# A change to a kernel

A Trainium2 kernel in Tile for eight cores. Each change is traced through the code before it is run; then its result is given, and at the end why.

## The inputs

From the reference program:

~~~python
kernel_name = 'mk_seq_postln_d1_jaxref_r8_f17f9a'
~~~

The reference program's inputs, by name, type and shape, before any split over the cores:

~~~text
L0_attn_x: bfloat16 [1, 1024, 512]
L0_attn_wq: bfloat16 [512, 4096]
L0_attn_wk: bfloat16 [512, 1024]
L0_attn_wv: bfloat16 [512, 1024]
L0_attn_wo: bfloat16 [4096, 512]
L0_ffn_ln_w: bfloat16 [512]
L0_ffn_gate_w: bfloat16 [1792, 512]
L0_ffn_up_w: bfloat16 [1792, 512]
L0_ffn_down_w: bfloat16 [512, 1792]
~~~

## The kernel

This version passes the check below. Parts that the changes do not touch are left out, as marked.

~~~python
import numpy as np
import ml_dtypes
import concourse.bass as bass
from concourse import mybir
from concourse.libnrt import PhysicalAddress, get_dma_mask_from_physical
BF = mybir.dt.bfloat16
F32 = mybir.dt.float32
ALU = mybir.AluOpType
ACTF = mybir.ActivationFunctionType
ET = mybir.EngineType
T, HID, HD, NH = 1024, 512, 128, 4
GROUPS = [list(range(8))]
IT = 112
RMS_EPS = 1e-5
LN_EPS = 1e-5
SCALE = float(1.0 / np.sqrt(HD))
GROUP_ROWS = (((1, 4), (4, 8)), ((1, 8),))
RL_LO, RL_HI = float(np.exp(-60.0)), float(np.exp(40.0))
T0 = (5, 0)
NT = (3, 5)
M = (48, 80)
def input_shard_spec():
    c = ("core_a", "core_b", "hbm")
    return {
        "L0_attn_wq": (None, c),
        "L0_attn_wk": (None, c),
        "L0_attn_wv": (None, c),
        "L0_ffn_ln_w": (c,),
        "L0_ffn_gate_w": (None, c),
        "L0_ffn_up_w": (None, c),
        "L0_ffn_down_w": (None, c),
    }
def _rank0(arm):
    k = int(arm) % 128
    for dst in range(k - k % 8, k - k % 8 + 8):
        pa = PhysicalAddress.from_phys(dst, node_id=arm.node_id_4)
        if pa.to_logical() == arm.logical - arm.logical % 8:
            return pa, get_dma_mask_from_physical(k, dst)
def _rope_tables():
    THETA, FACTOR, HI_FF, LO_FF, ORIG_MAX = (500000.0, 8.0, 4.0, 1.0, 1024)
# ... lines 41 to 53 left out
def kernel(tc, ins, outs):
# ... lines 55 to 69 left out
    ):
        warm = wp.tile([128, 512], BF, name="warm")
        nc.vector.memset(warm[:], 0.0)
        warm2 = wp.tile([128, 1], BF, name="warm2")
        ident_t = wp.tile([128, 128], BF, name="ident")
        ident = ident_t[:]
        mask_t = wp.tile([128, 128], BF, name="mask")
        mask = mask_t[:]
        x_sb = wp.tile([128, 2880], BF, name="x_sb")
        xs = x_sb[:, 0:2048].rearrange("p (t h) -> p t h", t=4)
        xo = wp.tile([128, 256], BF, name="xo")
        xoT = wp.tile([128, 2, 128], BF, name="xoT")
        wq = wp.tile([128, 4, 512], BF, name="wq")
        wk = wp.tile([128, 4, 128], BF, name="wk")
        wv = wp.tile([128, 4, 128], BF, name="wv")
        wo = wp.tile([128, 32, 512], BF, name="wo")
        tabs = wp.tile([128, 2, T], BF, name="tabs")
        gw = wp.tile([128, 7, 128], BF, name="gw")
        uw = wp.tile([128, 7, 128], BF, name="uw", tag="gu")
        dw = wp.tile([128, 4, 2 * IT], BF, name="dw")
        lnw = wp.tile([128, 1], BF, name="lnw")
        xres = [wp.tile([80, HID], BF, name=f"xres{c}") for c in range(2)]
        z0 = wp.tile([80, HID], BF, name="z0")
        nx0 = wp.tile([128, HID], BF, name="nx0")
        aoT0 = wp.tile([128, 4, 80], BF, name="aoT0")
        nc.gpsimd.memset(ident, 1.0)
        nc.gpsimd.affine_select(
            ident, ident, pattern=[[1, 128]], compare_op=ALU.is_equal, fill=0.0, base=0, channel_multiplier=-1
        )
        nc.gpsimd.memset(mask, 1.0)
        nc.gpsimd.affine_select(
            mask, mask, pattern=[[1, 128]], compare_op=ALU.is_ge, fill=0.0, base=0, channel_multiplier=-1
        )
        slab = wp.tile([128, 2, 7, 128], BF, name="slab")
        wall = wp.tile([128, 8, 1792], BF, name="wall")
        dwall = wp.tile([128, 7, 1024], BF, name="dwall")
        send = [wp.tile([128, NT[c], NH, 128], BF, name=f"send{c}") for c in (0, 1)]
        recv_t = [wp.tile([(128, 80)[c], 8, HID], BF, name=f"recv{c}") for c in (0, 1)]
        recv = [recv_t[c][0 : M[c]] for c in (0, 1)]
        nc.vector.memset(recv_t[0][:], 0.0)
        res = [wp.tile([M[c], HID], BF, name=f"res{c}") for c in range(2)]
        gat_t = wp.tile([128, 7, HID], BF, name="gat")
        gat = [gat_t[80:128], gat_t[0:80]]
        cnt = wp.tile([1, 16], BF, name="cnt")
        cnts = wp.tile([1, 8, 16], BF, name="cnts")
        rls = wp.tile([128, NH, 8], F32, name="rls")
        bad = wp.tile([128, 32], F32, name="bad")
        badc = wp.tile([128, 1], BF, name="badc")
        ones = wp.tile([128, 80], BF, name="ones")
        flag_f = wp.tile([1, 1], F32, name="flag_f")
        flag = wp.tile([1, 1], mybir.dt.int32, name="flag")
        nc.gpsimd.memset(ones[:], 1.0)
        nc.gpsimd.memset(cnt[:], 0.0)
        eps = wp.tile([80, 1], F32, name="eps")
        nc.gpsimd.memset(eps[:], LN_EPS)
        mhalf = wp.tile([80, 1], F32, name="mhalf")
        nc.gpsimd.memset(mhalf[:], -0.5)
        lnwc = wp.tile([128, 1], F32, name="lnwc")
        v1 = wp.tile([128, 8, 129], BF, name="v1")
        nc.gpsimd.memset(v1[:, :, 128:129], 1.0)
        xTa = wp.tile([128, 4, 512], BF, name="xTa")
        xTb = wp.tile([128, 8, 256], BF, name="xTb")
        xTbv = xTb[:].rearrange("p (t a) (j c) -> p t a j c", a=2, j=2)
        kq = wp.tile([128, 1 + NH, T], BF, name="kq")
        aTv = lambda v: v.rearrange("p (k m) -> p k m", k=8)
        xaf, xbf = xTa[:].rearrange("p a b -> p (a b)"), xTb[:].rearrange("p a b -> p (a b)")
        aT = [
            [aTv(xbf[:, 384 * g : 384 * g + 384]) for g in range(4)],
            [aTv(xaf[:, 640 * g : 640 * g + 640]) for g in range(3)] + [aTv(x_sb[:, 2240:2880])],
        ]
        hTs = [x_sb[:, 1120 * c : 1120 * c + 1120].rearrange("p (n m) -> p n m", n=14) for c in (0, 1)]
        dwp = gw[:].rearrange("p a b -> p (a b)").rearrange("p (k n i) -> p k n i", k=4, n=14)
        shared = [xTb[:], wall[:], dwall[:], cnts[:], gat[0], gat[1]] + recv
        cx = {}
        with (
            tc.collective(replica_groups=GROUPS, shared_outs=shared, sems=9) as cc,
            tc.manual_schedule(engines={ET.PE, ET.SP, ET.Activation}),
        ):
            cx["cc"], cx["sems"] = cc, cc.sems
            xv = x[0].rearrange("(t p) h -> p t h", p=128)
            tabv = tab[:, :].rearrange("p (c t) -> p c t", c=2)
            def load_x(eng, t, n=1):
                eng.dma_start(out=xs[:, t : t + n, :], in_=xv[:, t : t + n, :])
            load_x(nc.sync, 0)
            load_x(nc.scalar, 1)
            load_x(nc.sync, 2)
            load_x(nc.scalar, 3)
            def load_w(eng, wt, key, n0, n1):
                eng.dma_start(
                    out=wt[:].rearrange("p (a j) n -> p a j n", a=2)[:, :, :, n0:n1],
                    in_=ins[key].rearrange("(a p j) n -> p a j n", a=2, j=2)[:, :, :, n0:n1],
                )
# ... lines 162 to 169 left out
            for a in range(2):
                nc.scalar.dma_start(
                    out=wq[:, 2 * a : 2 * a + 2].rearrange("p j n -> p (j n)"),
                    in_=ins["L0_attn_wq"].rearrange("(a p j) n -> a p (j n)", a=2, j=2)[a],
                )
            nc.sync.dma_start(out=tabs[:, :, 0:512], in_=tabv[:, :, 0:512])
            load_w(nc.sync, wv, "L0_attn_wv", 0, 128)
            nc.sync.dma_start(out=tabs[:, :, 512:1024], in_=tabv[:, :, 512:1024])
            def zeros():
                for t in (xres[0], z0, nx0, aoT0):
                    nc.gpsimd.memset(t[:], 0.0)
            def zero_gat():
                for arm in tc.SwitchCoreId([ET.Pool]):
                    if arm.logical % 8:
                        nc.gpsimd.memset(gat_t[:], 0.0)
            def load_gu():
                for b in range(2):
                    nc.sync.dma_start(
                        out=lnw[64 * b : 64 * b + 64, :], in_=ins["L0_ffn_ln_w"].rearrange("(p o) -> p o", o=1)
                    )
                nc.gpsimd.tensor_scalar_mul(lnwc[:], lnw[:], float((1.0 + RMS_EPS) ** -0.5))
                for wt, key in ((gw, "L0_ffn_gate_w"), (uw, "L0_ffn_up_w")):
                    nc.sync.dma_start(
                        out=wt[:].rearrange("p j c -> p (j c)"),
                        in_=ins[key].rearrange("(p n) h -> p (n h)", p=128),
                    )
            def load_dw():
                nc.sync.dma_start(out=dw[:], in_=ins["L0_ffn_down_w"].rearrange("(k p) n -> p k n", p=128))
            def load_rest():
                xr = x[0].rearrange("(m r) h -> m r h", r=8)
                for c in (1, 0):
                    nc.sync.dma_start(
                        out=xres[c][0 : M[c]],
                        in_=xr[16 * T0[c] : 16 * T0[c] + M[c], bass.ds(pid, 1), :].rearrange("m r h -> m (r h)"),
                    )
                wov = ins["L0_attn_wo"].rearrange("(k p) n -> p k n", p=128)
                nc.sync.dma_start(out=wo[:], in_=wov)
            nc.scalar.activation(warm2[:], warm[:, 0:1], ACTF.Exp)
            pw = ps_m.tile([128, 512], F32, name="psm")
# ... lines 209 to 211 left out
            def xtr(t):
                pool, name = ((ps_s, "pss"), (ps_m, "psm"))[t // 2]
                pt = pool.tile([128, 4, 128], BF, name=name)
                for k in range(4):
                    c = 256 * (k // 2)
                    nc.tensor.transpose(pt[:, k, :], xs[:, t, c + k % 2 : c + 256 : 2], ident)
                nc.vector.tensor_copy(xTa[:, :, bass.ts(t, 128)], pt[:])
            def share_x():
                pt = ps_s.tile([128, 2, 128], BF, name="pss")
                for j in range(2):
                    nc.tensor.transpose(pt[:, j, :], xo[:, j:256:2], ident)
                nc.scalar.copy(xoT[:], pt[:])
                nc.scalar.copy(lnw[:], xoT[:, 0, 0:1])
                cc, sem = cx["cc"], cx["sems"][7]
                inc = cc.remote_dma_broadcast_einops(
                    xTb[:], xoT[:].rearrange("p j c -> p (j c)"), remote_sem=sem, repeat="R p f -> S p R f"
                )
                cc.wait_inc(sem, inc, acquire=[xTb[:]])
            def proj_rope(units, psum, pool_t1=False, defer=False, own=False):
                pool, name = psum
                raw, t1, t2 = (
                    tp.tile([128, 1, 512], BF, name=n + "o", bufs=1) if own else tp.tile([128, 2, 512], BF, name=n)
                    for n in ("raw", "t1", "t2")
                )
                for b, (ii, hf) in enumerate(units):
                    ps = pool.tile([128, 512], F32, name=name)
# ... lines 238 to 255 left out
                    def rest(b=b, ii=ii, hf=hf, sin=sin):
                        nc.vector.tensor_mul(t2[0:64, b], raw[64:128, b], sin[64:128])
                        nc.vector.tensor_mul(t2[64:128, b], raw[0:64, b], sin[0:64])
                        nc.vector.tensor_add(kq[:, ii, bass.ts(hf, 512)], t1[:, b], t2[:, b])
# ... lines 260 to 262 left out
            def vproj(g, psum):
                pv = psum[0].tile([128, 4, 128], F32, name=psum[1])
                for t in range(4):
                    for k in range(4):
                        nc.tensor.matmul(
                            pv[:, t, :], xTbv[:, t, k // 2, k % 2, :] if g else xTa[:, k, bass.ts(t, 128)], wv[:, k, :], start=k == 0, stop=k == 3
                        )
                nc.scalar.copy(v1[:, 4 * g : 4 * g + 4, 0:128], pv[:])
            def slab_gu(wi, wt):
                pt = ps_m.tile([128, 7, 128], BF, name="psm")
                for j in range(7):
                    nc.tensor.transpose(pt[:, j, :], wt[:, j, :], ident)
                nc.vector.tensor_scalar(slab[:, wi], pt[:], lnwc[:], None, op0=ALU.mult)
            def permute_d():
                nc.vector.tensor_copy(dwp.rearrange("p k n i -> p k i n"), dw[:].rearrange("p k (i n) -> p k i n", n=14))
            def slab_d():
                dslab = wp.tile([IT, 1024], BF, name="dslab", tag="gu")
                pt = ps_m.tile([IT, 2, 512], BF, name="psm")
                for a in range(2):
                    for k in range(4):
                        nc.tensor.transpose(
                            pt[:, a, bass.ts(k, 128)],
                            dwp[:, k, 7 * a : 7 * a + 7, :].rearrange("p n i -> p (n i)"), ident,
                        )
                nc.vector.tensor_copy(dslab[:], pt[:].rearrange("p a b -> p (a b)"))
                return dslab
            def gather(dst, src, sem):
                cc = cx["cc"]
                inc = cc.remote_dma_broadcast_einops(
                    dst, src.rearrange_multi_partition("(n i) c -> n i c", i=16), remote_sem=sem,
                    repeat="R n i c -> S (R i) n c",
                )
                cc.wait_inc(sem, inc, acquire=[dst])
            PLAN = {
                1: (
# ... lines 298 to 311 left out
            def s_group(c, h, g):
                if g == 0:
                    st[c, h] = dict(P=pp.tile([128, 2816], BF, name="P"), at={}, tot=0)
                d = st[c, h]
                blocks, diag = PLAN[c][g]
                ps = ps_s.tile([128, 2, 512], F32, name="pss")
                n0 = sum(b[4] for b in blocks if b[0] == 0)
                n1 = sum(b[4] for b in blocks if b[0] == 1)
                for bank, o, j, t, n in blocks:
                    nc.tensor.matmul(
                        ps[:, bank, 128 * o : 128 * (o + n)], kq[:, 0, bass.ts(j, 128)],
                        kq[:, 1 + h, 128 * t : 128 * (t + n)], start=True, stop=True,
                    )
                    for i in range(n):
                        d["at"][j, t + i] = d["tot"] + 128 * (n0 * bank + o + i)
                dst = d["P"][:, d["tot"] : d["tot"] + 128 * (n0 + n1)]
                if n0 == n1:
                    dst, src = dst.rearrange("p (b q) -> p b q", b=2), ps[:, :, 0 : 128 * n0]
                else:
                    src = ps[:].rearrange("p a b -> p (a b)")[:, 0 : 128 * (n0 + n1)]
                nc.scalar.activation(dst, src, ACTF.Exp, scale=SCALE)
                if diag:
                    o, step, n = diag
                    o = d["tot"] + 128 * o
                    blk = d["P"][:, o : o + 128 * step * n].rearrange("p (b q) -> p b q", b=n)[:, :, 0:128]
                    nc.vector.tensor_mul(blk, blk, mask.unsqueeze(1).to_broadcast([128, n, 128]))
                d["tot"] += 128 * (n0 + n1)
            def av(c, h, ts, psum=(ps_o, "pso")):
                d = st[c, h]
                n, t0 = len(ts), ts[0]
                po = psum[0].tile([128, 3, 129], F32, name=psum[1])
                for i, ti in enumerate(ts):
                    t = T0[c] + ti
                    for j in range(t + 1):
                        o = d["at"][j, t]
                        nc.tensor.matmul(po[:, i, :], d["P"][:, o : o + 128], v1[:, j, :], start=j == 0, stop=j == t)
                rl = rls[:, h, T0[c] + t0 : T0[c] + t0 + n]
                nc.vector.reciprocal(rl, po[:, 0:n, 128])
                nc.vector.tensor_mul(
                    send[c][:, t0 : t0 + n, h, :], po[:, 0:n, 0:128], rl.unsqueeze(2).to_broadcast([128, n, 128])
                )
            def exchange(c):
                cc, sem = cx["cc"], cx["sems"][1 + c]
                inc = cc.remote_dma_broadcast_einops(
                    recv[c], send[c][:].rearrange("p t h d -> p t (h d)"), remote_sem=sem,
                    rearrange="R (a S) t c -> S (t a) R c",
                )
                cc.wait_inc(sem, inc, acquire=[recv[c]])
            def ln_stats(halves, m):
                s6 = tp.tile([80, 2, 6], F32, name="s6")
                for i in range(2):
                    nc.vector.bn_stats(s6[0:m, i], halves[i])
                mv = tp.tile([80, 2], F32, name="mv")
                nc.vector.bn_aggr(mv[0:m], s6[0:m])
                return mv
            def ln_scale(mv, m, rms, pool_nb=False):
                rs = tp.tile([80, 1], F32, name=f"rs{rms}")
                eps = LN_EPS * RMS_EPS / (1.0 + RMS_EPS) if rms else LN_EPS
                vv = tp.tile([80, 1], F32, name=f"vv{rms}")
                nc.vector.tensor_scalar_add(vv[0:m], mv[0:m, 1:2], eps)
                nc.gpsimd.tensor_tensor(rs[0:m], vv[0:m], mhalf[0:m], op=ALU.pow)
                nb = tp.tile([80, 1], F32, name=f"nb{rms}")
                if pool_nb:
                    nc.gpsimd.tensor_scalar(nb[0:m], rs[0:m], mv[0:m, 0:1], -1.0, op0=ALU.mult, op1=ALU.mult)
                else:
                    nc.vector.scalar_tensor_tensor(
                        nb[0:m], rs[0:m], -1.0, mv[0:m, 0:1], op0=ALU.mult, op1=ALU.mult
                    )
                return rs, nb
            def ln_apply(dst, halves, mv, rs, nb, m, both, perm=False):
                for i in (1, 0):
                    d, src = dst[:, bass.ts(i, 256)], halves[i]
                    if perm:
                        d = dst.rearrange("m (k x) -> m k x", k=4)[:, :, 64 * i : 64 * i + 64]
                        d = d.rearrange("m k (r i) -> m k r i", r=4)
                        src = src.rearrange("m (r k i) -> m k r i", k=4, r=4)
                    if i == 0 and both:
                        nc.vector.tensor_scalar(d, src, mv[0:m, 0:1], rs[0:m], op0=ALU.subtract, op1=ALU.mult)
                    else:
                        nc.scalar.activation(d, src, ACTF.Identity, scale=rs[0:m], bias=nb[0:m])
            fs = [{}, {}]
            def tr(c, g, psum=(ps_m, "psm"), copy=nc.vector.tensor_copy):
                m = M[c]
                pt = psum[0].tile([128, 8, m], BF, name=psum[1])
                for i in range(8):
                    k = 8 * g + i
                    nc.tensor.transpose(
                        pt[:, i, :], recv_t[c][:, k // 4, bass.ts(k % 4, 128)], ident[0 : (128, 80)[c], 0:m]
                    )
                copy(aT[c][g], pt[:])
            def oproj(c, g, part=False, ks=range(8)):
                m = M[c]
                if g == 0 and "py" not in fs[c]:
                    fs[c]["py"] = ps_m.tile([128, 4, 128], F32, name="psm")
                    for hc in range(4):
                        nc.tensor.matmul(
                            fs[c]["py"][:, hc, 0:m], xres[c][:, bass.ts(hc, 128)], ident[0:80, 0:m], start=hc == 0,
                            stop=False, skip_group_check=True,
                        )
                    if part:
                        return
                py = fs[c]["py"]
                for k in [8 * g + k for k in ks]:
                    for hc in range(4):
                        nc.tensor.matmul(
                            py[:, hc, 0:m], wo[:, k, bass.ts(hc, 128)], aT[c][g][:, k % 8, :], start=False,
                            stop=k == 31 and hc == 3, skip_group_check=True,
                        )
                if g == 3:
                    yT = aoT0 if c == 0 else tp.tile([128, 4, 80], BF, name="aoT", bufs=1)
                    for b in (0, 2) if c == 1 else (0,):
                        e = b + 2 if c == 1 else 4
                        nc.vector.tensor_copy(yT[:, b:e, 0:m], py[:, b:e, 0:m])
                    fs[c]["aoT"] = yT
            def transpose_rows(halves, yT, m):
                for i in range(len(halves)):
                    for b in range(2):
                        nc.tensor.matmul(
                            halves[i][:, bass.ts(b, 128)], yT[:, 2 * i + b, 0:m], ident, start=b == 0, stop=b == 1,
                            skip_group_check=True,
                        )
            def resid(c):
                m = M[c]
                tiles = [ps_o.tile([128, 256], F32, name="pso")[:] for i in range(2)]
                transpose_rows([t[0:80] for t in tiles], fs[c]["aoT"], 80)
                halves = [t[0:m] for t in tiles]
                mv = ln_stats(halves, m)
                fs[c].update(halves=halves, mv=mv)
                scale(c, "rms")
            def scale(c, what):
                fs[c][what] = ln_scale(fs[c]["mv"], M[c], int(what == "rms"), True)
            def apply(c, what):
                m, f = M[c], fs[c]
                t = {"z": z0, "nx": nx0}[what] if c == 0 else tp.tile([80, HID], BF, name=what, bufs=1)
                rs, nb = f["rms" if what == "nx" else "ln"]
                ln_apply(t[0:m], f["halves"], f["mv"], rs, nb, m, what == "nx", what == "nx")
                f[what] = t
            def nxtr(c):
                m = M[c]
                K = (128, 80)[c]
                pt = ps_m.tile([128, 4, 128], BF, name="psm")
                for k in range(4):
                    nc.tensor.transpose(pt[:, k, 0:m], fs[c]["nx"][0:K, bass.ts(k, 128)], ident[0:K, 0:m])
                nxT = tp.tile([128, 4, 80], BF, name="nxT")
                nc.vector.tensor_copy(nxT[:, :, 0:m], pt[:, :, 0:m])
                fs[c]["nxT"] = nxT
                fs[c]["hT"] = hTs[c]
            def gateup(c, q):
                m = M[c]
                n = min(4, 14 - 4 * q)
                nxT, hT = fs[c]["nxT"], fs[c]["hT"]
                if c == 1:
                    pg_t = ps_s.tile([128, 2, 512], F32, name="pss")
                else:
                    pool, name = ((ps_s, "pss"), (ps_o, "pso"))[q // 2]
                    pg_t = pool.tile([128, 2, 192], F32, name=name)
                for i in range(n):
                    for w in range(2):
                        for k in range(4):
                            b, o = (4 * q + i) % 2, 896 * w + 128 * ((4 * q + i) // 2)
                            nc.tensor.matmul(
                                pg_t[:, w, i * m : i * m + m], wall[:, 4 * b + k, o : o + 128], nxT[:, k, 0:m],
                                start=k == 0, stop=k == 3,
                            )
                g, u = pg_t[:, 0, 0 : n * m], pg_t[:, 1, 0 : n * m]
                th = tp.tile([128, 320], F32, name="th", bufs=4)
                nc.scalar.activation(th[:, 0 : n * m], g, ACTF.Silu)
                nc.vector.tensor_mul(
                    hT[:, 4 * q : 4 * q + n, 0:m],
                    th[:, 0 : n * m].rearrange("p (a b) -> p a b", a=n),
                    u.rearrange("p (a b) -> p a b", a=n),
                )
            def down(c, f, ns=range(14), hcs=None):
                m = M[c]
                cols = range(4) if f is None else (2 * f, 2 * f + 1)
                hcs = hcs or cols
                if ns[0] == 0:
                    pool, name = (ps_o, "pso") if hcs == (3,) else ((ps_s, "pss"), (ps_m, "psm"))[c]
                    pd_t = pool.tile([128, 4, 128], F32, name=name)
                    fs[c].setdefault(("pd", f), {}).update({hc: pd_t[:, i, 0:m] for i, hc in enumerate(hcs)})
                    fs[c]["pd_t", f] = pd_t
                    for hc in hcs:
                        nc.tensor.matmul(
                            fs[c]["pd", f][hc], fs[c]["z"][0:80, bass.ts(hc, 128)], ident[0:80, 0:m],
                            start=hc == hcs[0], stop=False, skip_group_check=True,
                        )
                pd = fs[c]["pd", f]
                for n in ns:
                    for hc in hcs:
                        o = 512 * (n // 7) + 128 * hc
                        nc.tensor.matmul(
                            pd[hc], dwall[:, n % 7, o : o + 128], fs[c]["hT"][:, n, 0:m],
                            start=False, stop=n == 13 and (f == 1 or hc == cols[-1]), skip_group_check=True,
                        )
                if ns[-1] == 13:
                    if ("yT", f) not in fs[c] or hcs[0] == cols[0]:
                        fs[c]["yT", f] = tp.tile(
                            [128, len(cols), 80 if f is None else m], BF, name="yT" if f is None else f"yT{f}", bufs=1
                        )
                    yT = fs[c]["yT", f]
                    if f == 1:
                        nc.vector.tensor_copy(yT[:, hcs[0] - 2, 0:m], pd[hcs[0]])
                    else:
                        nc.vector.tensor_copy(yT[:, :, 0:m], fs[c]["pd_t", f][:, 0 : len(cols), 0:m])
            def back(c):
                m = M[c]
                halves = fs[c]["out"] = []
                for i in range(2):
                    pf_t = ps_m.tile([128, 256], F32, name="psm")
                    halves.append(pf_t[0:m, :])
                transpose_rows(halves, fs[c]["yT", None], m)
                fs[c]["mv"] = ln_stats(halves, m)
            def back_half(c, f):
                m = M[c]
                if f == 0:
                    fs[c].update(out=[], s6=tp.tile([80, 2, 6], F32, name="s6"))
                pool, name = ((ps_o, "pso"), (ps_m, "psm"))[f]
                pf_t = pool.tile([128, 256], F32, name=name)
# ... lines 530 to 534 left out
                if f == 1:
                    mv = tp.tile([80, 2], F32, name="mv")
                    nc.vector.bn_aggr(mv[0:m], s6[0:m])
                    fs[c]["mv"] = mv
            def finish(c, scale=None):
                m, mv, halves = M[c], fs[c]["mv"], fs[c]["out"]
                if c == 1:
                    rs, nb = scale or ln_scale(mv, m, 0)
                else:
                    rs = tp.tile([80, 1], F32, name="rs0")
                    nc.scalar.activation(rs[0:m], mv[0:m, 1:2], ACTF.Sqrt, bias=eps[0:m])
                    nc.vector.reciprocal(rs[0:m], rs[0:m])
                    nb = tp.tile([80, 1], F32, name="nb0")
                    nc.vector.scalar_tensor_tensor(
                        nb[0:m], rs[0:m], -1.0, mv[0:m, 0:1], op0=ALU.mult, op1=ALU.mult
                    )
                ln_apply(res[c][:, 0:HID], halves, mv, rs, nb, m, True)
                cc = cx["cc"]
                sems = (cx["sems"][3 + c], cx["sems"][8] if c == 0 else cx["sems"][3 + c])
                for arm in tc.SwitchCoreId([ET.Pool]):
                    pa, mask = _rank0(arm)
                    r = arm.logical % 8
                    if r:
                        cc.remote_dma(
                            gat[c][:, r - 1, :], res[c][:], remote_sem=sems[r // 4], pid=pa.pnc, routing_id=pa.rid,
                            dma_engine_mask=mask,
                        )
                    else:
                        chip = int(arm) % 128 - int(arm) % 8
                        me = int(arm) % 128
                        for lo, hi in GROUP_ROWS[c]:
                            inc = sum(
                                get_dma_mask_from_physical(k, me).bit_count()
                                for k in range(chip, chip + 8)
                                if lo <= PhysicalAddress.from_phys(k, node_id=arm.node_id_4).to_logical() % 8 < hi
                            )
                            cc.wait_inc(sems[lo // 4], inc, acquire=[gat[c][:, lo - 1 : hi - 1, :]])
            def store(c):
                ov = out[0].rearrange("(m r) h -> m r h", r=8)
                ov = ov[16 * T0[c] : 16 * T0[c] + M[c]]
                nc.sync.dma_start(out=ov[:, 0, :], in_=res[c][:])
                for lo, hi in GROUP_ROWS[c]:
                    nc.sync.dma_start(out=ov[:, lo:hi, :], in_=gat[c][:, lo - 1 : hi - 1, :])
            def count_bad():
                r = rls[:].rearrange("p a b -> p (a b)")
                nc.vector.tensor_scalar(bad[:], r, RL_LO, None, op0=ALU.is_ge)
                nc.vector.scalar_tensor_tensor(bad[:], r, RL_HI, bad[:], op0=ALU.is_le, op1=ALU.mult)
                nc.vector.tensor_scalar(bad[:], bad[:], -1.0, 1.0, op0=ALU.mult, op1=ALU.add)
                with nc.allow_low_precision("a count: only whether it is zero matters"):
                    nc.vector.tensor_reduce(badc[:], bad[:], op=ALU.add, axis=mybir.AxisListType.X)
            def share_bad():
                pb = ps_o.tile([80, 1], F32, name="pso")
                nc.tensor.matmul(pb[:], ones[:], badc[:], start=True, stop=True)
                nc.vector.tensor_copy(cnt[:, 0:1], pb[0:1])
                cc, sem = cx["cc"], cx["sems"][6]
                inc = cc.remote_dma_broadcast_einops(cnts[:], cnt[:], remote_sem=sem, repeat="R p c -> S p R c")
                cc.wait_inc(sem, inc, acquire=[cnts[:]])
            def any_bad():
                nc.vector.tensor_reduce(
                    flag_f[:], cnts[:, :, 0:1], op=ALU.add, axis=mybir.AxisListType.XY
                )
                nc.vector.tensor_scalar(flag_f[:], flag_f[:], 0.5, None, op0=ALU.is_ge)
                nc.vector.tensor_copy(flag[:], flag_f[:])
            def safe_attention(c, h):
                for ti in range(NT[c]):
                    t = T0[c] + ti
                    w = 128 * (t + 1)
                    ps = ps_s.tile([128, 2, 512], F32, name="pss")
# ... lines 603 to 614 left out
                    mx = tp.tile([128, 1], F32, name="mx")
                    nc.vector.tensor_reduce(mx[:], sc[:, 0:w], op=ALU.max, axis=mybir.AxisListType.X)
                    nc.vector.tensor_scalar_mul(mx[:], mx[:], -SCALE)
                    P = pp.tile([128, 2816], BF, name="P")
                    l = tp.tile([128, 1], F32, name="l")
# ... lines 620 to 624 left out
                    pt = ps_m.tile([128, T], BF, name="psm")
# ... lines 626 to 628 left out
                    po = ps_o.tile([128, 128], F32, name="pso")
# ... lines 630 to 650 left out
            rope4()
            rope4 = proj_rope(((4, 1),), O, True, True, True)
            s_group(1, 0, 1)
            av(1, 0, (0, 1))
            vproj(1, Mm)
            s_group(1, 3, 0)
            av(1, 1, (0, 1))
            rope4()
            with tc.manual_schedule(engines={ET.DVE}):
                s_group(1, 1, 1)
                av(1, 2, (0, 1), Mm)
                av(1, 0, (2, 3, 4))
# ... lines 663 to 669 left out
            av(1, 3, (2, 3, 4))
            exchange(1)
            s_group(0, 0, 2)
            slab_gu(0, gw)
            permute_d()
            s_group(0, 0, 3)
            slab_gu(1, uw)
            gather(wall[:], slab[:].rearrange("p w j c -> p (w j c)"), cx["sems"][0])
            zero_gat()
            fill = {
# ... lines 680 to 698 left out
            with tc.manual_schedule(engines={ET.DVE, ET.Pool}):
# ... lines 700 to 702 left out
                share_bad()
                gather(dwall[:], dslab[:], cx["sems"][5])
                oproj(1, 3)
                tr(0, 0, S, nc.scalar.copy)
                tr(0, 1, S, nc.scalar.copy)
                oproj(0, 0, True)
                resid(1)
                oproj(0, 0)
                tr(0, 2, S)
                tr(0, 3, S)
                apply(1, "nx")
                scale(1, "ln")
                apply(1, "z")
                oproj(0, 1)
                oproj(0, 2)
                nxtr(1)
                oproj(0, 3)
                gateup(1, 0)
                resid(0)
                scale(0, "ln")
                gateup(1, 1)
                apply(0, "nx")
                gateup(1, 2)
                gateup(1, 3)
                apply(0, "z")
                down(1, None, range(7))
                nxtr(0)
                down(1, None, range(7, 14))
                gateup(0, 0)
                back(1)
                gateup(0, 1)
                fin = ln_scale(fs[1]["mv"], M[1], 0, True)
                gateup(0, 2)
                gateup(0, 3)
                finish(1, fin)
                nc.scalar.activation(warm2[:], warm[:, 0:1], ACTF.Sqrt)
                down(0, 0, range(8))
                down(0, 1, range(8), (2,))
                down(0, 0, range(8, 14))
                down(0, 1, range(8, 14), (2,))
                down(0, 1, range(14), (3,))
# ... lines 744 to 750 left out
        with tc.If(redo != 0):
            with tc.collective(replica_groups=GROUPS, shared_outs=shared[4:], sems=5) as cc:
# ... lines 753 to 757 left out
                for c in (1, 0):
                    fs[c].pop("py")
                    for g in range(4):
                        tr(c, g, S)
                        oproj(c, g)
                    resid(c)
                    scale(c, "ln")
                    apply(c, "nx")
                    apply(c, "z")
                    nxtr(c)
                    for q in range(4):
                        gateup(c, q)
                    down(c, None)
                    back(c)
                    finish(c)
                    store(c)
~~~

## The check

Each version is built for the chip and then run in the instruction-level simulator with its race detector on. The run must end, and the outputs must be finite and agree with the reference within bounds. A version can fail by a data race, a semaphore race, a deadlock, NaN or inf, wrong values, a read of memory that it has not written, or a refusal by the build. The simulator fills memory that was never written with NaN and refuses most reads of bytes that still belong to an earlier tile. Tile gives a tile its slot at its first write; tiles of one tag take their slots in the order in which the code first writes them, while other ready work may be reordered; a deadlock over slots is found when the kernel is built.

## Change 1, to the kernel above

~~~diff
--- before.py
+++ after.py
@@ -86,12 +86,11 @@
         tabs = wp.tile([128, 2, T], BF, name="tabs")
         gw = wp.tile([128, 7, 128], BF, name="gw")
         uw = wp.tile([128, 7, 128], BF, name="uw", tag="gu")
+        gwp = wp.tile([128, 7, 128], BF, name="gwp")
+        uwp = wp.tile([128, 7, 128], BF, name="uwp")
         dw = wp.tile([128, 4, 2 * IT], BF, name="dw")
-        lnw = wp.tile([128, 1], BF, name="lnw")
+        lnw = wp.tile([128, 64], BF, name="lnw")
         xres = [wp.tile([80, HID], BF, name=f"xres{c}") for c in range(2)]
-        z0 = wp.tile([80, HID], BF, name="z0")
-        nx0 = wp.tile([128, HID], BF, name="nx0")
-        aoT0 = wp.tile([128, 4, 80], BF, name="aoT0")
         nc.gpsimd.memset(ident, 1.0)
         nc.gpsimd.affine_select(
             ident, ident, pattern=[[1, 128]], compare_op=ALU.is_equal, fill=0.0, base=0, channel_multiplier=-1
@@ -116,15 +115,16 @@
         bad = wp.tile([128, 32], F32, name="bad")
         badc = wp.tile([128, 1], BF, name="badc")
         ones = wp.tile([128, 80], BF, name="ones")
+        avg = wp.tile([128, 128], BF, name="avg")
         flag_f = wp.tile([1, 1], F32, name="flag_f")
         flag = wp.tile([1, 1], mybir.dt.int32, name="flag")
         nc.gpsimd.memset(ones[:], 1.0)
         nc.gpsimd.memset(cnt[:], 0.0)
         eps = wp.tile([80, 1], F32, name="eps")
         nc.gpsimd.memset(eps[:], LN_EPS)
-        mhalf = wp.tile([80, 1], F32, name="mhalf")
+        mhalf = wp.tile([128, 1], F32, name="mhalf")
         nc.gpsimd.memset(mhalf[:], -0.5)
-        lnwc = wp.tile([128, 1], F32, name="lnwc")
+        lnwc = wp.tile([128, 64], F32, name="lnwc")
         v1 = wp.tile([128, 8, 129], BF, name="v1")
         nc.gpsimd.memset(v1[:, :, 128:129], 1.0)
         xTa = wp.tile([128, 4, 512], BF, name="xTa")
@@ -176,23 +176,29 @@
             load_w(nc.sync, wv, "L0_attn_wv", 0, 128)
             nc.sync.dma_start(out=tabs[:, :, 512:1024], in_=tabv[:, :, 512:1024])
             def zeros():
-                for t in (xres[0], z0, nx0, aoT0):
-                    nc.gpsimd.memset(t[:], 0.0)
+                nc.gpsimd.memset(xres[0][:], 0.0)
+                nc.gpsimd.memset(avg[:], 1.0 / HID)
             def zero_gat():
                 for arm in tc.SwitchCoreId([ET.Pool]):
                     if arm.logical % 8:
                         nc.gpsimd.memset(gat_t[:], 0.0)
             def load_gu():
-                for b in range(2):
-                    nc.sync.dma_start(
-                        out=lnw[64 * b : 64 * b + 64, :], in_=ins["L0_ffn_ln_w"].rearrange("(p o) -> p o", o=1)
-                    )
+                nc.sync.dma_start(
+                    out=lnw[:], in_=ins["L0_ffn_ln_w"].rearrange("(o h) -> o h", o=1).to_broadcast([128, 64])
+                )
                 nc.gpsimd.tensor_scalar_mul(lnwc[:], lnw[:], float((1.0 + RMS_EPS) ** -0.5))
                 for wt, key in ((gw, "L0_ffn_gate_w"), (uw, "L0_ffn_up_w")):
                     nc.sync.dma_start(
                         out=wt[:].rearrange("p j c -> p (j c)"),
                         in_=ins[key].rearrange("(p n) h -> p (n h)", p=128),
                     )
+            def weigh_gu(wt, wtp):
+                nc.gpsimd.tensor_tensor(
+                    wtp[:].rearrange("p j (b k i) -> p (j b) k i", b=2, k=4),
+                    wt[:].rearrange("p j (b i k) -> p (j b) k i", b=2, k=4),
+                    lnwc[:].rearrange("p (i k) -> p k i", k=4).unsqueeze(1).to_broadcast([128, 14, 4, 16]),
+                    op=ALU.mult,
+                )
             def load_dw():
                 nc.sync.dma_start(out=dw[:], in_=ins["L0_ffn_down_w"].rearrange("(k p) n -> p k n", p=128))
             def load_rest():
@@ -221,7 +227,7 @@
                 for j in range(2):
                     nc.tensor.transpose(pt[:, j, :], xo[:, j:256:2], ident)
                 nc.scalar.copy(xoT[:], pt[:])
-                nc.scalar.copy(lnw[:], xoT[:, 0, 0:1])
+                nc.scalar.copy(lnw[:, 0:1], xoT[:, 0, 0:1])
                 cc, sem = cx["cc"], cx["sems"][7]
                 inc = cc.remote_dma_broadcast_einops(
                     xTb[:], xoT[:].rearrange("p j c -> p (j c)"), remote_sem=sem, repeat="R p f -> S p R f"
@@ -272,7 +278,7 @@
                 pt = ps_m.tile([128, 7, 128], BF, name="psm")
                 for j in range(7):
                     nc.tensor.transpose(pt[:, j, :], wt[:, j, :], ident)
-                nc.vector.tensor_scalar(slab[:, wi], pt[:], lnwc[:], None, op0=ALU.mult)
+                nc.vector.tensor_copy(slab[:, wi], pt[:])
             def permute_d():
                 nc.vector.tensor_copy(dwp.rearrange("p k n i -> p k i n"), dw[:].rearrange("p k (i n) -> p k i n", n=14))
             def slab_d():
@@ -357,6 +363,8 @@
                     rearrange="R (a S) t c -> S (t a) R c",
                 )
                 cc.wait_inc(sem, inc, acquire=[recv[c]])
+            def perm(v):
+                return v.rearrange("m (p k) -> m k p", k=4)
             def ln_stats(halves, m):
                 s6 = tp.tile([80, 2, 6], F32, name="s6")
                 for i in range(2):
@@ -364,13 +372,12 @@
                 mv = tp.tile([80, 2], F32, name="mv")
                 nc.vector.bn_aggr(mv[0:m], s6[0:m])
                 return mv
-            def ln_scale(mv, m, rms, pool_nb=False):
-                rs = tp.tile([80, 1], F32, name=f"rs{rms}")
-                eps = LN_EPS * RMS_EPS / (1.0 + RMS_EPS) if rms else LN_EPS
-                vv = tp.tile([80, 1], F32, name=f"vv{rms}")
-                nc.vector.tensor_scalar_add(vv[0:m], mv[0:m, 1:2], eps)
+            def ln_scale(mv, m, pool_nb=False):
+                rs = tp.tile([80, 1], F32, name="rs")
+                vv = tp.tile([80, 1], F32, name="vv")
+                nc.vector.tensor_scalar_add(vv[0:m], mv[0:m, 1:2], LN_EPS)
                 nc.gpsimd.tensor_tensor(rs[0:m], vv[0:m], mhalf[0:m], op=ALU.pow)
-                nb = tp.tile([80, 1], F32, name=f"nb{rms}")
+                nb = tp.tile([80, 1], F32, name="nb")
                 if pool_nb:
                     nc.gpsimd.tensor_scalar(nb[0:m], rs[0:m], mv[0:m, 0:1], -1.0, op0=ALU.mult, op1=ALU.mult)
                 else:
@@ -378,14 +385,11 @@
                         nb[0:m], rs[0:m], -1.0, mv[0:m, 0:1], op0=ALU.mult, op1=ALU.mult
                     )
                 return rs, nb
-            def ln_apply(dst, halves, mv, rs, nb, m, both, perm=False):
+            def ln_apply(dst, halves, mv, rs, nb, m):
                 for i in (1, 0):
-                    d, src = dst[:, bass.ts(i, 256)], halves[i]
-                    if perm:
-                        d = dst.rearrange("m (k x) -> m k x", k=4)[:, :, 64 * i : 64 * i + 64]
-                        d = d.rearrange("m k (r i) -> m k r i", r=4)
-                        src = src.rearrange("m (r k i) -> m k r i", k=4, r=4)
-                    if i == 0 and both:
+                    d = perm(dst)[:, 2 * i : 2 * i + 2]
+                    src = halves[i].rearrange("m (k p) -> m k p", k=2)
+                    if i == 0:
                         nc.vector.tensor_scalar(d, src, mv[0:m, 0:1], rs[0:m], op0=ALU.subtract, op1=ALU.mult)
                     else:
                         nc.scalar.activation(d, src, ACTF.Identity, scale=rs[0:m], bias=nb[0:m])
@@ -405,7 +409,7 @@
                     fs[c]["py"] = ps_m.tile([128, 4, 128], F32, name="psm")
                     for hc in range(4):
                         nc.tensor.matmul(
-                            fs[c]["py"][:, hc, 0:m], xres[c][:, bass.ts(hc, 128)], ident[0:80, 0:m], start=hc == 0,
+                            fs[c]["py"][:, hc, 0:m], perm(xres[c][:])[:, hc], ident[0:80, 0:m], start=hc == 0,
                             stop=False, skip_group_check=True,
                         )
                     if part:
@@ -414,15 +418,12 @@
                 for k in [8 * g + k for k in ks]:
                     for hc in range(4):
                         nc.tensor.matmul(
-                            py[:, hc, 0:m], wo[:, k, bass.ts(hc, 128)], aT[c][g][:, k % 8, :], start=False,
+                            py[:, hc, 0:m], perm(wo[:, k, :])[:, hc], aT[c][g][:, k % 8, :], start=False,
                             stop=k == 31 and hc == 3, skip_group_check=True,
                         )
                 if g == 3:
-                    yT = aoT0 if c == 0 else tp.tile([128, 4, 80], BF, name="aoT", bufs=1)
-                    for b in (0, 2) if c == 1 else (0,):
-                        e = b + 2 if c == 1 else 4
-                        nc.vector.tensor_copy(yT[:, b:e, 0:m], py[:, b:e, 0:m])
-                    fs[c]["aoT"] = yT
+                    y = fs[c]["y"] = tp.tile([128, 4, m], BF, name=f"y{c}", bufs=1)
+                    nc.vector.tensor_copy(y[:], py[:, :, 0:m])
             def transpose_rows(halves, yT, m):
                 for i in range(len(halves)):
                     for b in range(2):
@@ -430,36 +431,41 @@
                             halves[i][:, bass.ts(b, 128)], yT[:, 2 * i + b, 0:m], ident, start=b == 0, stop=b == 1,
                             skip_group_check=True,
                         )
-            def resid(c):
-                m = M[c]
-                tiles = [ps_o.tile([128, 256], F32, name="pso")[:] for i in range(2)]
-                transpose_rows([t[0:80] for t in tiles], fs[c]["aoT"], 80)
-                halves = [t[0:m] for t in tiles]
-                mv = ln_stats(halves, m)
-                fs[c].update(halves=halves, mv=mv)
-                scale(c, "rms")
-            def scale(c, what):
-                fs[c][what] = ln_scale(fs[c]["mv"], M[c], int(what == "rms"), True)
+            def mean_of(c, v):
+                m = M[c]
+                pm = ps_o.tile([128, m], F32, name="pso")
+                for k in range(4):
+                    nc.tensor.matmul(pm[:], avg[:], v[:, k, :], start=k == 0, stop=k == 3)
+                return pm
+            def mean(c):
+                fs[c]["mean"] = mean_of(c, fs[c]["y"])
+            def center(c):
+                m = M[c]
+                d = fs[c]["d"] = tp.tile([128, 4, m], F32, name=f"d{c}", bufs=1)
+                sq = fs[c]["sq"] = tp.tile([128, 4, m], BF, name=f"sq{c}", bufs=1)
+                mu = fs[c]["mean"][:].unsqueeze(1).to_broadcast([128, 4, m])
+                nc.vector.tensor_tensor(d[:], fs[c]["y"][:], mu, op=ALU.subtract)
+                nc.scalar.activation(sq[:], d[:], ACTF.Square)
+            def var(c):
+                m = M[c]
+                pv = mean_of(c, fs[c]["sq"])
+                vv = tp.tile([128, 2, m], F32, name=f"vv{c}", bufs=1)
+                rs = fs[c]["rs"] = tp.tile([128, 2, m], F32, name=f"rs{c}", bufs=1)
+                for i, e in enumerate((LN_EPS * RMS_EPS / (1.0 + RMS_EPS), LN_EPS)):
+                    nc.vector.tensor_scalar_add(vv[:, i], pv[:], e)
+                for i in range(2):
+                    nc.gpsimd.tensor_tensor(rs[:, i], vv[:, i], mhalf[:].to_broadcast([128, m]), op=ALU.pow)
             def apply(c, what):
-                m, f = M[c], fs[c]
-                t = {"z": z0, "nx": nx0}[what] if c == 0 else tp.tile([80, HID], BF, name=what, bufs=1)
-                rs, nb = f["rms" if what == "nx" else "ln"]
-                ln_apply(t[0:m], f["halves"], f["mv"], rs, nb, m, what == "nx", what == "nx")
-                f[what] = t
-            def nxtr(c):
-                m = M[c]
-                K = (128, 80)[c]
-                pt = ps_m.tile([128, 4, 128], BF, name="psm")
-                for k in range(4):
-                    nc.tensor.transpose(pt[:, k, 0:m], fs[c]["nx"][0:K, bass.ts(k, 128)], ident[0:K, 0:m])
-                nxT = tp.tile([128, 4, 80], BF, name="nxT")
-                nc.vector.tensor_copy(nxT[:, :, 0:m], pt[:, :, 0:m])
-                fs[c]["nxT"] = nxT
-                fs[c]["hT"] = hTs[c]
+                m, i = M[c], int(what == "zT")
+                t = fs[c][what] = tp.tile([128, 4, m], BF, name=f"{what}{c}", bufs=1)
+                eng = nc.gpsimd if i else nc.vector
+                eng.tensor_tensor(
+                    t[:], fs[c]["d"][:], fs[c]["rs"][:, i].unsqueeze(1).to_broadcast([128, 4, m]), op=ALU.mult
+                )
             def gateup(c, q):
                 m = M[c]
                 n = min(4, 14 - 4 * q)
-                nxT, hT = fs[c]["nxT"], fs[c]["hT"]
+                nxT, hT = fs[c]["nxT"], hTs[c]
                 if c == 1:
                     pg_t = ps_s.tile([128, 2, 512], F32, name="pss")
                 else:
@@ -470,7 +476,7 @@
                         for k in range(4):
                             b, o = (4 * q + i) % 2, 896 * w + 128 * ((4 * q + i) // 2)
                             nc.tensor.matmul(
-                                pg_t[:, w, i * m : i * m + m], wall[:, 4 * b + k, o : o + 128], nxT[:, k, 0:m],
+                                pg_t[:, w, i * m : i * m + m], wall[:, 4 * b + k, o : o + 128], nxT[:, k, :],
                                 start=k == 0, stop=k == 3,
                             )
                 g, u = pg_t[:, 0, 0 : n * m], pg_t[:, 1, 0 : n * m]
@@ -490,18 +496,13 @@
                     pd_t = pool.tile([128, 4, 128], F32, name=name)
                     fs[c].setdefault(("pd", f), {}).update({hc: pd_t[:, i, 0:m] for i, hc in enumerate(hcs)})
                     fs[c]["pd_t", f] = pd_t
-                    for hc in hcs:
-                        nc.tensor.matmul(
-                            fs[c]["pd", f][hc], fs[c]["z"][0:80, bass.ts(hc, 128)], ident[0:80, 0:m],
-                            start=hc == hcs[0], stop=False, skip_group_check=True,
-                        )
                 pd = fs[c]["pd", f]
                 for n in ns:
                     for hc in hcs:
-                        o = 512 * (n // 7) + 128 * hc
+                        o = 512 * (n // 7)
                         nc.tensor.matmul(
-                            pd[hc], dwall[:, n % 7, o : o + 128], fs[c]["hT"][:, n, 0:m],
-                            start=False, stop=n == 13 and (f == 1 or hc == cols[-1]), skip_group_check=True,
+                            pd[hc], perm(dwall[:, n % 7, o : o + 512])[:, hc], hTs[c][:, n, 0:m],
+                            start=n == 0 and hc == hcs[0], stop=n == 13 and (f == 1 or hc == cols[-1]), skip_group_check=True,
                         )
                 if ns[-1] == 13:
                     if ("yT", f) not in fs[c] or hcs[0] == cols[0]:
@@ -510,9 +511,12 @@
                         )
                     yT = fs[c]["yT", f]
                     if f == 1:
-                        nc.vector.tensor_copy(yT[:, hcs[0] - 2, 0:m], pd[hcs[0]])
+                        nc.vector.tensor_add(yT[:, hcs[0] - 2, 0:m], pd[hcs[0]], fs[c]["zT"][:, hcs[0]])
                     else:
-                        nc.vector.tensor_copy(yT[:, :, 0:m], fs[c]["pd_t", f][:, 0 : len(cols), 0:m])
+                        nc.vector.tensor_add(
+                            yT[:, :, 0:m], fs[c]["pd_t", f][:, 0 : len(cols), 0:m],
+                            fs[c]["zT"][:, cols[0] : cols[-1] + 1],
+                        )
             def back(c):
                 m = M[c]
                 halves = fs[c]["out"] = []
@@ -539,7 +543,7 @@
             def finish(c, scale=None):
                 m, mv, halves = M[c], fs[c]["mv"], fs[c]["out"]
                 if c == 1:
-                    rs, nb = scale or ln_scale(mv, m, 0)
+                    rs, nb = scale or ln_scale(mv, m)
                 else:
                     rs = tp.tile([80, 1], F32, name="rs0")
                     nc.scalar.activation(rs[0:m], mv[0:m, 1:2], ACTF.Sqrt, bias=eps[0:m])
@@ -548,7 +552,7 @@
                     nc.vector.scalar_tensor_tensor(
                         nb[0:m], rs[0:m], -1.0, mv[0:m, 0:1], op0=ALU.mult, op1=ALU.mult
                     )
-                ln_apply(res[c][:, 0:HID], halves, mv, rs, nb, m, True)
+                ln_apply(res[c][:], halves, mv, rs, nb, m)
                 cc = cx["cc"]
                 sems = (cx["sems"][3 + c], cx["sems"][8] if c == 0 else cx["sems"][3 + c])
                 for arm in tc.SwitchCoreId([ET.Pool]):
@@ -656,6 +660,8 @@
             s_group(1, 3, 0)
             av(1, 1, (0, 1))
             rope4()
+            weigh_gu(gw, gwp)
+            weigh_gu(uw, uwp)
             with tc.manual_schedule(engines={ET.DVE}):
                 s_group(1, 1, 1)
                 av(1, 2, (0, 1), Mm)
@@ -670,10 +676,10 @@
             av(1, 3, (2, 3, 4))
             exchange(1)
             s_group(0, 0, 2)
-            slab_gu(0, gw)
+            slab_gu(0, gwp)
             permute_d()
             s_group(0, 0, 3)
-            slab_gu(1, uw)
+            slab_gu(1, uwp)
             gather(wall[:], slab[:].rearrange("p w j c -> p (w j c)"), cx["sems"][0])
             zero_gat()
             fill = {
@@ -706,32 +712,31 @@
                 tr(0, 0, S, nc.scalar.copy)
                 tr(0, 1, S, nc.scalar.copy)
                 oproj(0, 0, True)
-                resid(1)
+                mean(1)
+                center(1)
                 oproj(0, 0)
                 tr(0, 2, S)
                 tr(0, 3, S)
-                apply(1, "nx")
-                scale(1, "ln")
-                apply(1, "z")
+                var(1)
                 oproj(0, 1)
+                apply(1, "nxT")
+                apply(1, "zT")
                 oproj(0, 2)
-                nxtr(1)
                 oproj(0, 3)
                 gateup(1, 0)
-                resid(0)
-                scale(0, "ln")
+                mean(0)
+                center(0)
                 gateup(1, 1)
-                apply(0, "nx")
+                var(0)
                 gateup(1, 2)
+                apply(0, "nxT")
+                apply(0, "zT")
                 gateup(1, 3)
-                apply(0, "z")
-                down(1, None, range(7))
-                nxtr(0)
-                down(1, None, range(7, 14))
+                down(1, None)
                 gateup(0, 0)
                 back(1)
                 gateup(0, 1)
-                fin = ln_scale(fs[1]["mv"], M[1], 0, True)
+                fin = ln_scale(fs[1]["mv"], M[1], True)
                 gateup(0, 2)
                 gateup(0, 3)
                 finish(1, fin)
@@ -760,11 +765,11 @@
                     for g in range(4):
                         tr(c, g, S)
                         oproj(c, g)
-                    resid(c)
-                    scale(c, "ln")
-                    apply(c, "nx")
-                    apply(c, "z")
-                    nxtr(c)
+                    mean(c)
+                    center(c)
+                    var(c)
+                    apply(c, "nxT")
+                    apply(c, "zT")
                     for q in range(4):
                         gateup(c, q)
                     down(c, None)
~~~

### Trace

1. The hunks in order.
- `gwp`, `uwp` added (1792 B each); `lnw`, `lnwc` become 64 wide; `z0`, `nx0`, `aoT0` go.
- `avg` [128,128] BF added; `mhalf` becomes 128 rows.
- `zeros` now clears `xres[0]` and fills `avg`; `load_gu` broadcasts the ln weight; `weigh_gu` is new on Pool.
- `share_x` writes `lnw[:, 0:1]`; `slab_gu` becomes a copy.
- `perm` is new; `ln_scale` and `ln_apply` lose arguments, with tags `rs`, `vv`, `nb`.
- `oproj` strides `xres` and `wo` by 4 and writes `y{c}`.
- `resid`, `scale`, `nxtr` are replaced by `mean`, `center`, `var`, a new `apply`, with tags `d`, `sq`, `vv`, `rs`, `nxT`, `zT` per c.
- `down` strides `dwall`, drops the z matmul and adds `zT` at evacuation.
- The call sequence changes in the main and redo paths. No semaphore index changes.

2. Gate/up layout. Each core holds 64 hidden entries, and a `wt` row is (j, b, h64). `weigh_gu` reads h64 = 4i+k and writes column 64b+16k+i. After the transpose that column is the slab partition. `gather` splits it as n=4b+k, i, and lands it at partition 16R+i, slot n. So `wall[16R+i, 4b+k]` is hidden 64R+4i+k = 4(16R+i)+k. First: R=0,i=0,k=0 gives 0. Middle: R=3,i=5,k=2 gives 214 = 4·53+2. Last: R=7,i=15,k=3 gives 511. The new order is hidden = 4p+k.

3. Does `y` use the same order? `perm` is "m (p k) -> m k p", so `perm(wo[:, k, :])[:, hc]` takes hidden 4p+hc, and `xres` takes the same. `y[p, hc]` is hidden 4p+hc. gateup multiplies `wall[:, 4*b+k]` by `nxT[:, k, :]`, matching step 2.

4. Operands of `weigh_gu`: j has step 128 and b step 64, so (j b) merges to 14 steps of 64. Each operand has three free dims, 14×4×16, on Pool from SBUF to SBUF. The vendor's form for a two-tensor instruction has three 3-D patterns; partitions come from dim 0. `lnwc` rearranged to k,i with a zero step over 14 gives the weight of h64=4i+k. The factor (1+RMS_EPS)^-0.5 is still applied by `tensor_scalar_mul` before the read.

5. Ordering of the weights. `lnw[:, 0:1]` is written by `share_x`; the DMA then covers all 64 columns of 128 partitions, so no part is left unset whichever comes first. The calls are in unseen lines, their order unchanged. `permute_d` writes `dwp`, which is `gw`; `weigh_gu(gw, gwp)` stands earlier and is a tracked reader, so that write waits for Pool. `dslab` shares tag "gu" with `uw`, whose last reader is now `weigh_gu(uw, uwp)`, also earlier in the code. `slab_gu` reads `gwp`/`uwp`, fully written: 14·64=896 columns.

6. Mean and variance. `avg` is 1/512, exact in BF. Four matmuls, start at k=0 and stop at k=3, sum 128×4 = 512 entries into every row of `pm` [128,m]; 80 fp32 is 320 B, inside one bank. `avg` is filled in `zeros`, whose call is unseen but which also clears `xres[0]`. `center` has one PSUM input (`mean`) and one SBUF input, legal under the PSUM page's one-PSUM-input rule for VectorE. `var` reads `pv` in PSUM with a scalar add; Pool's pow reads only `vv` and `mhalf` in SBUF, with `mhalf` now spanning 128 rows.

7. Epsilons: rms of a layer norm is (x−mu)/sqrt((1+e)(v+e·e'/(1+e))), which index 0 of `rs` with the folded factor gives. Index 1 uses LN_EPS. `i = int(what == "zT")` selects accordingly. The square is rounded to BF before averaging over 512 entries, a small error.

8. `down` without the seed matmul. At n=0 and hc==hcs[0], start clears the bank's bits; does hc=1 then accumulate on old data? The Trainium skill's PSUM page says a matmul without `first_mm` overwrites where the bit is clear, and `pd_t` is 4·128·4 = 2048 B, its own bank. For c=1, hc 0 starts, hc 1..3 overwrite columns 128i..128i+79, and n=1..13 accumulate. For c=0, f=0, the set is (0,1); (2,) and (3,) each have their own tile and start. The evacuation reads only 0:m columns.

9. The z addition: f=None adds `zT[:, 0:4]`, [128,4,m]; f=0 adds `zT[:, 0:2]`; f=1 adds `zT[:, hc]`, [128,48]. Shapes agree, and PSUM is one operand. `dwall` keeps natural hidden order in each 512, so `perm(...)[:, hc]` gives 4p+hc again.

10. Output order: `halves[i]` column 128b+p is hidden 4p+2i+b. `ln_apply` writes `perm(dst)[:, 2i:2i+2]` from src (k p), k=2: i=1, k=1, p=127 goes to 511. Both halves cover all 512 columns. bn_stats does not depend on order. `back_half` is partly unseen; its yT layout is the same blocks.

11. Unwritten rows? `y` is written over all 128 partitions and m columns; so are `d`, `sq`, `nxT`, `zT`. The removed zero rows of `z0`, `nx0`, `aoT0` have no reader left in the printed lines. `xres[0]` rows 48 to 79 are still zeroed.

12. Slots. Each pso tile of `mean` has its last reader in `center`, and that of `var` in its scalar adds, before the next pso allocation in the code. Two psm tiles of nxtr are gone. `y1` frees py(1) before py(0) is opened; `y0` frees py(0) before `down(1, None)`. On PE, `mean(1)` waits for the DVE copy of `y1`, whose matmuls come earlier. `var(1)` waits for ACT's Square, issued after the two earlier copies. No backward edge.

13. A name: `var(0)` makes `rs0` [128,2,48] with bufs=1, and `finish(0)` makes `rs0` [80,1] with the pool's default. If they share a tag, is a cycle made? The older tile's last reader is `apply(0, "zT")`; `finish(0)` follows `down(0, ...)`, which reads `zT`, so release comes first. The slot is sized to the larger. Whether differing bufs on one tag is refused is not stated. `ln_scale`'s `rs`, `vv` are separate names.

14. Redo path: `mean`, `center`, `var`, `apply` recreate every name before use, and `down(c, None)` for c=0 reads `zT` of width 48 into yT 0:48. Old tiles have no later readers.

15. Space: persistent tiles grow by about 1.5 KiB and temporaries by roughly 4 to 5 KiB; pool sizes are in left-out lines, so no total can be formed.

16. No printed line gives a fault. The riskiest new access is the start-less n=0 matmul in `down`, closed by `start=n == 0 and hc == hcs[0]` clearing that bank first. Residual risks are the shared name `rs0` and unseen space. The expected result is a pass.

Verdict before the run: it passes the check (chance of passing: 75 in 100).

### Result

The version was refused by the build.

~~~text
AssertionError: In a pool, same tags must have the same bufs, align_bytes and offset, but bufs 2 != 1 or align_bytes 32 != 32 or offset None != None for rs0
~~~

## Trying a fix

Step 13 found this fault. The message's `rs0` is that shared name: `var(0)` asks for bufs 1, while `finish(0)` takes the default, 2; both have align_bytes 32 and offset None. Rename the tile new in `var`, which keeps both buffer counts.

~~~diff
--- before.py
+++ after.py
@@ -451,5 +451,5 @@
                 pv = mean_of(c, fs[c]["sq"])
                 vv = tp.tile([128, 2, m], F32, name=f"vv{c}", bufs=1)
-                rs = fs[c]["rs"] = tp.tile([128, 2, m], F32, name=f"rs{c}", bufs=1)
+                rs = fs[c]["rs"] = tp.tile([128, 2, m], F32, name=f"rsT{c}", bufs=1)
                 for i, e in enumerate((LN_EPS * RMS_EPS / (1.0 + RMS_EPS), LN_EPS)):
                     nc.vector.tensor_scalar_add(vv[:, i], pv[:], e)
~~~

The names `rsT0` and `rsT1` occur nowhere else in the printed lines, so `rs0` keeps only the tile of `finish` and its default bufs. The `var` tile for c = 0 takes 384 bytes per partition in a slot of its own. The build may now reach a limit it had not checked before: total space, which rests on unseen pool sizes, or slot order. The layout and the arithmetic follow through in the printed lines, so a pass is more likely than not. Chance of passing: 80 in 100.

The patched version was refused by the build.

~~~text
ValueError: Not enough space for pool "tmp" with 29.625 kb per partition, max_allocated=0 in MemoryType.SB. There was 24.6875 kb per partition left
Pool allocated at kernel.py:66
~~~

### A second try, on top of the first

The first fault is gone; space, which it hid, now shows. `tmp` asks for 29.625 KiB per partition and 24.6875 are left: 5056 bytes short. The printed `tp` tiles, padded to 32 bytes, add up to the 30336 asked. Change 1 adds `d` (1280 + 768), then `y`, `sq`, `vv`, `rsT`, `nxT` and `zT` at 640 + 384 each. The rope tiles' slots are idle by then. `d` can take tag `raw`, two slots of 2048. `y`, `sq` and `vv` can take `rawo`, `t1o` and `t2o`, one slot of 1024 each: the c = 1 tile is read by `mean`, `center` or `var` of 1 before the c = 0 tile is written. That saves 2048 + 3072 = 5120 bytes, and no persistent tile moves.

~~~diff
--- before.py
+++ after.py
@@ -423,5 +423,5 @@
                         )
                 if g == 3:
-                    y = fs[c]["y"] = tp.tile([128, 4, m], BF, name=f"y{c}", bufs=1)
+                    y = fs[c]["y"] = tp.tile([128, 4, m], BF, name=f"y{c}", tag="rawo", bufs=1)
                     nc.vector.tensor_copy(y[:], py[:, :, 0:m])
             def transpose_rows(halves, yT, m):
@@ -442,6 +442,6 @@
             def center(c):
                 m = M[c]
-                d = fs[c]["d"] = tp.tile([128, 4, m], F32, name=f"d{c}", bufs=1)
-                sq = fs[c]["sq"] = tp.tile([128, 4, m], BF, name=f"sq{c}", bufs=1)
+                d = fs[c]["d"] = tp.tile([128, 4, m], F32, name=f"d{c}", tag="raw")
+                sq = fs[c]["sq"] = tp.tile([128, 4, m], BF, name=f"sq{c}", tag="t1o", bufs=1)
                 mu = fs[c]["mean"][:].unsqueeze(1).to_broadcast([128, 4, m])
                 nc.vector.tensor_tensor(d[:], fs[c]["y"][:], mu, op=ALU.subtract)
@@ -450,5 +450,5 @@
                 m = M[c]
                 pv = mean_of(c, fs[c]["sq"])
-                vv = tp.tile([128, 2, m], F32, name=f"vv{c}", bufs=1)
+                vv = tp.tile([128, 2, m], F32, name=f"vv{c}", tag="t2o", bufs=1)
                 rs = fs[c]["rs"] = tp.tile([128, 2, m], F32, name=f"rsT{c}", bufs=1)
                 for i, e in enumerate((LN_EPS * RMS_EPS / (1.0 + RMS_EPS), LN_EPS)):
~~~

The pool falls from 30336 to 25216 bytes against 25280 left, so it fits by 64 bytes if `tmp` is the last SBUF pool, which is likely. The shared slots add waits, but each waits on a reader earlier in the code: the rope operations, or the c = 1 chain before the c = 0 chain; the redo path keeps that order. What remains is a fault that the space refusal hid, in the simulator's run or in slot order over PSUM. Chance of passing: 77 in 100.

The patched version passed the check.

The run confirms that both refusals are gone: the new name ends the clash of buffer counts, and the shared slots fit. This is a cure for the check; the patched version was not run on a chip. It gives up separate slots for the two row groups that `c` numbers: `y0`, `sq0` and `vv0` now wait for the readers of `y1`, `sq1` and `vv1`.

"The rope tiles' slots are idle by then" is likely, but it rests partly on left-out lines. "Change 1 adds" is false of `nxT`: `nxtr` already made such a tile in two slots of 640 bytes, so only its split by `c` is new. The c = 1 tile of `y` likewise takes the place of `aoT`, which had one slot of 640 bytes. `rsT` could have taken `t1` instead of one of the single slots; no run tested any of these moves alone.

## Why change 1 failed

In Tile a tile's tag defaults to its name, and one tag shares one set of slots, so every `tile()` call of a pool with that tag must agree on `bufs`. `ln_scale` used to make the name as `f"rs{rms}"` with rms 0, and `finish` makes it directly. Both left `bufs` out, so they agreed.

The second refusal follows from another rule. Without `offset=`, a pool reserves, for each tag, its number of slots times its largest tile, whether or not the tiles of different tags are live together. Tiles with a new name for each `c` therefore all count, even after the rope tiles have done their work. Tiles that share a tag share its slots, at the price that a later one, once the slots are taken, waits for the release of an earlier one. Before the change the printed tiles of `tmp` came to 26176 bytes instead of 30336, and the persistent tiles, which change 1 also makes larger, left more room, so the kernel fitted.

On a chip. The build refuses this version, so no program exists and nothing reaches a chip.

The trace in hindsight. Step 13 found the exact pair and then let it go with "Whether differing bufs on one tag is refused is not stated." It tested only the order of release. Tile's rule that tiles of one tag share `bufs` slots leaves no meaning for two counts on one tag, so the mismatch was a likely refusal. The printed code pointed the same way, since the older calls both omitted `bufs`. Step 16's "No printed line gives a fault" is false, since both calls that make `rs0` are printed; it kept `rs0` only as a residual risk.

Step 15's two growth figures hold: 3584 B of weights, 126 and 252 B for the ln weight, and 256 B of `avg`, less the 1024, 1024 and 640 B removed, come to 1530 B, and the padded temporaries grow by 4160 B once the clash is mended. Its "no total can be formed" no longer held for the temporaries once the first message gave the default: the printed tiles of `tp`, at two slots by default, add up to the 29.625 KiB that the build asked for. Unseen before the run were that default, which the first message then gave, and the space left. Step 16 rightly kept that as a risk.

Step 12's "No backward edge" was not tested by the refused version. The patched version, whose slots are shared more tightly, built and ran without a deadlock.

To carry over. When a change gives a pool tile a formatted name, expand it for every index and compare it with every other name in that pool: two calls that end with the same tag must come to the same `bufs`, where a call that leaves it out takes the pool's default. Then add up the pool, slots times largest tile for each tag, because without `offset=` every new tag takes space of its own.
